# A change to a kernel

A Trainium2 kernel in raw Bass. Each change is traced through the code before it is run; then its result is given, and at the end why.

## The inputs

From the reference program:

~~~python
kernel_name = 'mk_conv_attn_hybrid_d4_conv_nhwc96_r4_de6c17'
~~~

The reference program's inputs, by name, type and shape:

~~~text
x: float32 [32, 56, 56, 24]
L0_conv_ln1_g: float32 [24]
L0_conv_ln1_b: float32 [24]
L0_conv_wq: float32 [24, 24]
L0_conv_wk: float32 [24, 24]
L0_conv_wv: float32 [24, 24]
L0_conv_wo: float32 [24, 24]
L0_conv_bo: float32 [24]
L0_conv_w1: float32 [24, 96]
L0_conv_b1: float32 [96]
L0_conv_w2: float32 [96, 24]
L0_conv_b2: float32 [24]
L0_conv_ln2_g: float32 [24]
L0_conv_ln2_b: float32 [24]
L1_conv_ln_w: float32 [24]
L1_conv_ln_b: float32 [24]
L1_conv_w_in: float32 [24, 96]
L1_conv_b_in: float32 [96]
L1_conv_conv_w: float32 [3, 3, 48, 24]
L1_conv_conv_b: float32 [24]
L2_attn_w1: float32 [48, 24]
L2_attn_bn1_gamma: float32 [48]
L2_attn_bn1_beta: float32 [48]
L2_attn_bn1_mean: float32 [48]
L2_attn_bn1_var: float32 [48]
L2_attn_r: float32 [48, 48]
L2_attn_i: float32 [48, 48]
L2_attn_rb: float32 [48]
L2_attn_ib: float32 [48]
L2_attn_w2: float32 [24, 48]
L2_attn_bn2_gamma: float32 [24]
L2_attn_bn2_beta: float32 [24]
L2_attn_bn2_mean: float32 [24]
L2_attn_bn2_var: float32 [24]
L2_ffn_W1: float32 [96, 24]
L2_ffn_b1: float32 [96]
L2_ffn_W2: float32 [24, 96]
L2_ffn_b2: float32 [24]
L3_attn_w1: float32 [48, 24]
L3_attn_bn1_gamma: float32 [48]
L3_attn_bn1_beta: float32 [48]
L3_attn_bn1_mean: float32 [48]
L3_attn_bn1_var: float32 [48]
L3_attn_r: float32 [48, 48]
L3_attn_i: float32 [48, 48]
L3_attn_rb: float32 [48]
L3_attn_ib: float32 [48]
L3_attn_w2: float32 [24, 48]
L3_attn_bn2_gamma: float32 [24]
L3_attn_bn2_beta: float32 [24]
L3_attn_bn2_mean: float32 [24]
L3_attn_bn2_var: float32 [24]
L3_ffn_W1: float32 [96, 24]
L3_ffn_b1: float32 [96]
L3_ffn_W2: float32 [24, 96]
L3_ffn_b2: float32 [24]
~~~

## The kernel

This version passes the check below. Parts that the changes do not touch are left out, as marked.

~~~python
import numpy as np
from contextlib import ExitStack
import concourse.bass as bass
from concourse import mybir
from concourse.alu_op_type import AluOpType as ALU
F32 = mybir.dt.float32
F16 = mybir.dt.float16
F8 = mybir.dt.float8e5
ACT = mybir.ActivationFunctionType
AX = mybir.AxisListType
B, HW, C = 32, 56, 24
NTOK = HW * HW
QI = 4
NQ = B // QI
RW = 32
WS, SHIFT, NH, DH = 7, 3, 3, 8
L = WS * WS
NW = HW // WS
TW = NW * L
HID = 96
HC = HID // RW
CI = 48
TR = 8
TT = TR * HW
NT = HW // TR
EPS = 1e-5
BIG = 1e30
LARGE = 3.4028234e38
AHEAD = 6
BLOCK = 64
PAIR = 2 * CI
YR = 64 + CI
VW = DH + 1
PADL = 64
STEPS = NW * NW // 2
SIDE = PADL + L
HEADS_OF = [(0, 1), (2, 0), (1, 2)]
PADW = HW + 2
KEEP = [("center", 128), ("variance", 128), ("hmask", 3), ("wo", 128),
        ("bo", 1), ("b2", 1), ("cb", 1), ("f3", 2 * HW)]
NBN = 2 * (QI * CI + 2 * RW + 1)
RAW = [("d1", 128), ("d2", 128), ("wq", 128), ("wk", 128), ("wv", 3 * QI * 2 * VW), ("w1", HC * 128),
# ... lines 43 to 48 left out
def offsets(table):
    at, out = 0, {}
    for name, n in table:
        out[name] = (at, n)
        at += n
    return out, at
KEEP_AT, KEEP_N = offsets(KEEP)
RAW_AT, RAW_N = offsets(RAW)
RAW_LOADED = RAW_AT["w2"][0]
LN_WIN1, LN_WIN2, LN_CONV, LN_FIRST = 0, 1, 2, 7
def LN_MIX(l):
    return 3 + 2 * l
def LN_FFN(l):
    return 4 + 2 * l
GROUPS, GROUP_AT = 2, [0, HW // 2]
CHUNKS = 4
CR = [HW // 2 // CHUNKS] * 2
CW = [n * HW for n in CR]
def chunk_rows(g, c):
    at = GROUP_AT[g] + CR[g] * c
    return slice(HW * at, HW * (at + CR[g]))
FFN_SLOTS = NT + 3
NP = 4
PR = HW // NP
PT = PR * HW
PH = PT // 2
def _tile_order():
    order = [(LN_WIN2, i) for i in range(NW)]
    order += [(LN_CONV, i) for i in range(NP)] + [(LN_MIX(0), i) for i in range(NP)]
    for l in range(2):
        for s in range(FFN_SLOTS):
            if s < NT:
                order.append((LN_FFN(l), s))
            if l == 0 and 0 <= s - 2 < NT:
                order.append((LN_MIX(1), s - 2))
            if l == 1 and s < NW:
                order.append((LN_WIN1, s))
    return order
LN_ORDER = _tile_order()
LN_N = len(LN_ORDER)
LN_AT = {t: k for k, t in enumerate(LN_ORDER)}
LN_AT.update({(LN_FIRST, i): i - NW for i in range(NW)})
def ln_count(q, k):
    return q * LN_N + NW + k + 1
def ln_width(which):
    return TW if which in (LN_FIRST, LN_WIN1, LN_WIN2) else TT
def in_pairs(which):
    return which in (LN_CONV, LN_MIX(0))
def two_before(k):
    return k >= 2 or -NW + 2 <= k < 0
def center_bank(k):
    which, i = LN_ORDER[k] if k >= 0 else (LN_FIRST, k + NW)
    if which == LN_FIRST:
        return 4 + i % 4
    if which == LN_WIN2:
        return 6
    assert not in_pairs(which)
    return {LN_MIX(1): 1, LN_WIN1: 1}.get(which, 0)
def variance_bank(k):
    which, i = LN_ORDER[k] if k >= 0 else (LN_FIRST, k + NW)
    if which == LN_FIRST:
        return 2 + i % 2
    assert not in_pairs(which)
    if which == LN_WIN2:
        return 7
    return {LN_MIX(1): 3, LN_WIN1: 3}.get(which, 2)
def user_before(bank, k):
    same = [j for j in range(0 if k >= 0 else -NW, k)
            if not (j >= 0 and in_pairs(LN_ORDER[j][0])) and bank(j) == bank(k)]
    return same[-1] if same else None
MLP_ORDER = [0, NW - 1] + list(range(1, NW - 1))
def rows_needed(i):
    rows = {(h - SHIFT) % HW // WS for h in range(PR * i, PR * i + PR)}
    return max(MLP_ORDER.index(w) for w in rows) + 1
def score_bank(k):
    return 2 if k < AHEAD and k % 2 else 0
def query_bank(u):
    return 6 if u else 5
def key_bank(u):
    return 7 if u else 4
def down_bank(i):
    return 6 + (i + 1) % 2
ST_H, ST_F1, ST_F2, ST_I1, ST_I2, ST_FFN = range(6)
FOLDS = 14
HALF = HW // 2 + 1
ST_STEPS = [HW // 4, CI // 4, FOLDS + 2, 2 * CI // 8, HW // 4, NT]
MIX_STEPS = sum(ST_STEPS[:ST_FFN])
LAYER_STEPS = sum(ST_STEPS)
def step_of(l, stage, j=0):
    return l * LAYER_STEPS + sum(ST_STEPS[:stage]) + j
def stage_of(n):
    n %= LAYER_STEPS
    for stage, steps in enumerate(ST_STEPS):
        if n < steps:
            return stage, n
        n -= steps
def bank_of(n):
    stage, j = stage_of(n)
    if stage in (ST_F1, ST_F2):
        return 2 * (j % 4)
    return j % 8
def step_before(n):
    stage, j = stage_of(n)
    deep = 4 if stage in (ST_F1, ST_F2) else 8
    return n - deep if j >= deep else None
def on_scalar(n):
    stage, j = stage_of(n)
    if stage == ST_F2:
        return j >= FOLDS
    return stage != ST_FFN and j % 2 == 0
def scalar_fills(n):
    return sum(on_scalar(i) for i in range(n))
def vector_fills(n):
    return n - scalar_fills(n)
FILLS = 2 * LAYER_STEPS
SC_FILLS, VE_FILLS = scalar_fills(FILLS), vector_fills(FILLS)
CHUNK = 6
def build_kernel(nc, x, keep, raw, g2, g4, out, nq=NQ):
    ctx = ExitStack()
    with ctx:
        def sb(name, shape, dt=F32):
            return ctx.enter_context(nc.sbuf_tensor(name, shape, dt))
        def sem(name):
            return ctx.enter_context(nc.semaphore(name))
# ... lines 173 to 177 left out
        f1_all = nc.dram_tensor("f1_all", (2, 121, CI * 2 * HW), F32, kind="Internal").ap()
# ... lines 179 to 207 left out
        ps = ctx.enter_context(nc.psum_tensor("ps", [128, 8, 512], F32))
        def K(name):
            at, n = KEEP_AT[name]
            return keep_sb[:, at:at + n]
        def R(name):
            at, n = RAW_AT[name]
            return area_h[:, at:at + n]
        xhc = xh[:, :].rearrange("p (w h) -> p w h", h=64)
        def part(area, at, *shape):
            n = int(np.prod(shape))
            v = area[:, at:at + n]
            if len(shape) == 2:
                v = v.rearrange("p (a b) -> p a b", b=shape[1])
            if len(shape) == 3:
                v = v.rearrange("p (a b c) -> p a b c", b=shape[1], c=shape[2])
            return v, at + n
# ... lines 224 to 239 left out
        def value_blocks(b, jj):
            base = ring[64 * jj:64 * jj + L, b, :, 32 * jj:32 * jj + 1]
            return bass.AP(base.tensor, base.offset,
                           [*base.ap[0:1], [NH * PADL, 2 * NW], [PADL + DH, NH], [1, DH]])
# ... lines 244 to 253 left out
        def zcols(a, c, m):
            at = 2 * HALF * (CI * a + c)
            return area_h[0:112, at:at + m]
# ... lines 257 to 300 left out
        half_folded = sem("back_half_clipped")
        extra, filled, sc_kept, ve_kept = (
            sem("input_pads_set"), sem("mixer_filled"), sem("mixer_kept_by_scalar"),
            sem("mixer_kept_by_vector"))
# ... lines 305 to 308 left out
        N_WIN, N_SETUP_VE = 33, 34
        block = ctx.enter_context(nc.Block())
        def pair_banks(i):
            return ps[:, 2 * i:2 * i + 2, 0:PH]
        def halves(v):
            return v.rearrange("p (c n) -> p c n", n=PH)
        @block.sync
        def _(sp):
# ... lines 317 to 319 left out
            def load(q):
                sp.dma_start(xw[:, :], x[bass.ds(q, 1), :, :].rearrange("a p n -> (a p) n")
                             ).then_inc(x_loaded, 16)
            def store(q):
                for a, b in ((0, NT - 1), (NT - 1, NT)):
                    sp.wait_ge(ffn_added, q * 2 * NT + NT + b)
                    for j in range(QI):
                        sp.dma_start(out[bass.ds(q, 1), C * j:C * j + C, TT * a:TT * b].rearrange("a p n -> (a p) n"),
                                     xs[RW * j:RW * j + C, TT * a:TT * b]).then_inc(stored, 16)
# ... lines 329 to 355 left out
            def load_transforms():
                for r in (0, 64):
                    sp.dma_start(g2_sb[r:r + HW, :, HW:3 * HW], g2[0:HW, 0:HALF, :]).then_inc(tables_loaded, 16)
                    sp.dma_start(g2_sb[r:r + HW, :, 0:HW], g2[64:64 + HW, 0:HALF, 0:HW]).then_inc(tables_loaded, 16)
                sp.wait_ge(gaps_zeroed, 1)
                for r in (0, 64):
                    for g in range(2):
                        sp.dma_start(g4_sb[r + HALF * g:r + HALF * (g + 1), :, g, :], g4[r:r + HALF, :, :]
                                     ).then_inc(tables_loaded, 16)
            def load_table(q, l):
                sp.dma_start(f1s[0:121, :, :], f1_all[l].rearrange("p (s n) -> p s n", n=2 * HW)
                             ).then_inc(table_loaded, 16)
            def write_max_rows(q):
                for t in range(NW):
                    sp.wait_ge(max_kept, q * NW + t + 1)
                    sp.wait_ge(q_masked, q * NW + t + 1)
                    for j in range(QI):
                        g, jj = j // 2, j % 2
                        sp.dma_start(
                            qm[RW * j + 28:RW * j + 29, t % 3, :, :].rearrange("p w (h n) -> p (w h) n", n=L),
                            mxt[NW * NH * g:NW * NH * g + NW * NH, t % 2, PADL * jj:PADL * jj + L]
                        ).then_inc(max_rows, 16)
            def tables(q, between):
                if q == 0:
                    sp.wait_ge(max_rows, NW * 64)
                    load_transforms()
                sp.wait_ge(attended, q * NW + NW)
                sp.wait_ge(table_stored, 2 * CI // CHUNK * 16)
                load_table(q, 0)
                sp.wait_ge(reordered, q * NW + NW)
                between()
                sp.wait_ge(filled, q * FILLS + step_of(0, ST_F2))
                load_table(q, 1)
            for q in range(nq - 1):
# ... lines 390 to 397 left out
        def _(gp):
            def zero_ring():
                gp.memset(area_z, 0.0).then_inc(pads_ready, 1)
            def zero_key_pads():
                gp.memset(qk[:, :, :, L:PADL], 0.0).then_inc(ring_ready, 1)
            def ones_in_ring():
                gp.sem_inc(passed_gp, 1)
                for jj in range(2):
                    r = slice(64 * jj, 64 * jj + L)
                    for h, c in ((0, 24), (1, 25), (2, 26), (0, 27)):
                        o = PADL * h + RW * jj + c
                        ins = gp.memset(ring[r, :, :, o:o + 1], 1.0)
                ins.then_inc(ring_ready, 1)
# ... lines 411 to 452 left out
            def input_pads():
                gp.memset(xhc[:, 1:HW, HW:64], 0.0)
                gp.memset(xhc[:, 0, HW + 1:64], 0.0)
                gp.tensor_copy(xhc[:, 0, HW:HW + 1], spike[:, :]).then_inc(extra, 1)
            def hidden_fp8(q, l):
                for i in range(NT):
                    k = l * NT + i
                    gp.wait_ge(f_relu, (q * 2 * NT + k + 1) * HC)
                    if k >= 2:
                        gp.wait_ge(f_down, q * 2 * NT + k - 1)
                    gp.sem_inc(passed_gp, 1)
                    gp.tensor_copy(hq8[:, i % 2, :, :], r16, saturate=False).then_inc(f_hid, 1)
            for q in range(nq):
# ... lines 466 to 474 left out
                for n_row, i in enumerate(MLP_ORDER):
                    gp.wait_ge(mlp_added, q * NW + n_row + 1)
                    gp.sem_inc(passed_gp, 1)
                    top = WS - SHIFT
                    rows = ((0, WS, WS * i + SHIFT),) if i < NW - 1 else (
                        (0, top, HW - top), (top, WS, 0))
                    cols = ((0, NW - 1, 0, WS, SHIFT), (NW - 1, NW, 0, top, HW - top),
# ... lines 482 to 489 left out
                input_pads()
                gp.wait_ge(filled, q * FILLS + step_of(0, ST_I1))
                gp.sem_inc(passed_gp, 1)
                input_pads()
                hidden_fp8(q, 0)
                gp.wait_ge(filled, q * FILLS + step_of(1, ST_I2))
                gp.sem_inc(passed_gp, 1)
                zero_ring()
# ... lines 498 to 505 left out
        def mixer_move(stage, j, n):
            bank = bank_of(n)
            if stage == ST_H:
                at = h1[0:121, 0:1, 4 * j:4 * j + 1]
                dst = bass.AP(at.tensor, at.offset, [*at.ap[0:1], [64, 2], [120, CI], [1, 4]])
                return dst, ps[0:121, bank, 0:4 * PAIR].rearrange("p (w a s) -> p a s w", a=2, s=CI)
            if stage == ST_F1:
                return (tt[0:120, :, :, 8 * j:8 * j + 8].rearrange("p r k (s g) -> p (r k) s g", g=2),
                        ps[0:120, bank:bank + 2, 0:TT].rearrange("p g (s n) -> p n s g", n=2 * HW))
            if stage == ST_F2:
                return (zz[j % 2][0:112, :, 0:HALF:HALF - 1].rearrange("p s k -> p k s"),
                        ps[0:112, bank, 0:2 * PAIR].rearrange("p (k s) -> p k s", k=2))
            if stage == ST_I1:
                c = 8 * (j // 2)
                return (vv[0:122, :, CI * (j % 2) + c:CI * (j % 2) + c + 8],
# ... lines 521 to 523 left out
        def folded(j, n):
            w = min(4, HALF - 2 - 4 * (j // 2))
            dst = zz[j % 2][0:112, :, 1 + 4 * (j // 2):1 + 4 * (j // 2) + w]
            src = ps[0:112, bank_of(n):bank_of(n) + 2, :].rearrange("p b (i s) -> p s (b i)", i=2)
            return dst, src[:, PAIR:2 * PAIR, 0:w], src[:, 0:PAIR, 0:w]
        @block.scalar
        def _(act):
            act.wait_ge(su_ve, 1)
            act.activation(R("var"), R("var"), ACT.Sqrt).then_inc(su_sc, 1)
            def square(q, which, i):
                k = LN_AT[which, i]
                w = ln_width(which)
                act.wait_ge(centered, ln_count(q, k))
                if two_before(k):
                    act.wait_ge(var_made, ln_count(q, k - 2))
                if in_pairs(which):
                    act.activation(halves(sq[:, k % 2, :]), pair_banks(i), ACT.Square).then_inc(squared, 1)
                    return
                act.activation(sq[:, k % 2, 0:w], ps[:, center_bank(k), 0:w], ACT.Square
                               ).then_inc(squared, 1)
            def invert(q, which, i):
# ... lines 545 to 547 left out
                if in_pairs(which):
                    w = PT
                    act.activation(halves(lv[:, k % 2, :]), pair_banks(i), ACT.Ln).then_inc(logged, 1)
                else:
                    act.activation(lv[:, k % 2, 0:w], ps[:, variance_bank(k), 0:w], ACT.Ln
                                   ).then_inc(logged, 1)
# ... lines 554 to 558 left out
            def norm(q, which):
                for i in range(NW + 1):
                    if i < NW:
                        square(q, which, i)
                    if i >= 1:
                        invert(q, which, i - 1)
# ... lines 565 to 613 left out
            def mlp(q):
                for u in range(2 * NW):
                    act.wait_ge(up_made, q * 2 * NW + u + 1)
                    if u >= 4:
                        act.wait_ge(down_made, q * NW + u // 2 - 1)
                    b = 2 * (u % 3)
                    act.activation(hid[0:HID, u % 4, :, :], ps[0:HID, b:b + 2, 0:TW], ACT.Gelu
                                   ).then_inc(geglu, 1)
# ... lines 622 to 648 left out
            def mixer(q, l):
                for st in range(ST_FFN):
                    for j in range(ST_STEPS[st]):
                        n = step_of(l, st, j)
                        if on_scalar(n):
                            act.wait_ge(filled, q * FILLS + n + 1)
                            dst, src = mixer_move(st, j, n)
                            act.activation(dst, src, ACT.Relu if st in (ST_H, ST_F2) else ACT.Copy
                                           ).then_inc(sc_kept, 1)
            def ffn(q, l):
                for s in range(FFN_SLOTS):
# ... lines 660 to 696 left out
        def _(ve):
            n_su, n_half = [0], [0]
            def su(ins):
                n_su[0] += 1
                ins.then_inc(su_ve, 1)
                ve.wait_ge(su_ve, n_su[0])
# ... lines 703 to 751 left out
            def scale(q, which, i, o, **kw):
                k = LN_AT[which, i]
                w = ln_width(which)
                ve.wait_ge(root, ln_count(q, k))
                a, b = ps[:, center_bank(k), 0:w], rs[:, k % 2, 0:w]
                if len(o.shape) == 3:
                    a, b = (v.rearrange("p (h w) -> p h w", w=o.shape[2]) for v in (a, b))
                if kw:
                    ve.sem_inc(passed_ve, 1)
                ve.tensor_tensor(o, a, b, ALU.mult, **kw).then_inc(normed, 1)
            def scale_pair(q, which, i, o):
                k = LN_AT[which, i]
                ve.wait_ge(root, ln_count(q, k))
                a, b = (v.rearrange("p (h w) -> p h w", w=HW)
                        for v in (xs[:, PT * i:PT * i + PT], rs[:, k % 2, :]))
                ve.tensor_tensor(o, a, b, ALU.mult).then_inc(normed, 1)
            def scale_conv(q, i):
                scale_pair(q, LN_CONV, i, pad[:, 1 + PR * i:1 + PR * (i + 1), 1:1 + HW])
            def scale_first(q, i):
                scale_pair(q, LN_MIX(0), i,
                           xhc[:, :, PR * i:PR * (i + 1)].rearrange("p w h -> p h w"))
            def scale_windows(q, which, i):
                scale(q, which, i, xh[:, TW * i:TW * i + TW])
            def scale_mix(q, l, i):
                scale(q, LN_MIX(l), i,
                      xhc[:, :, TR * i:TR * i + TR].rearrange("p w h -> p h w"))
# ... lines 778 to 837 left out
            def mlp(q):
                for i in range(NW):
                    ve.wait_ge(down_made, q * NW + i + 1)
                    row = MLP_ORDER[i]
                    sl = slice(TW * row, TW * row + TW)
                    ve.scalar_tensor_tensor(xw[:, sl], ps[:, down_bank(i), 0:TW], K("b2"), xw[:, sl],
                                            ALU.add, ALU.add).then_inc(mlp_added, 1)
# ... lines 845 to 861 left out
            def mixer(q, l):
                for st in range(ST_FFN):
                    for j in range(ST_STEPS[st]):
                        n = step_of(l, st, j)
                        if not on_scalar(n):
                            ve.wait_ge(filled, q * FILLS + n + 1)
                            if st == ST_F2:
                                dst, back, front = folded(j, n)
                                ve.tensor_scalar(dst, back, clip[:, 0:1], clip[:, 1:2], ALU.max, ALU.min
# ... lines 871 to 873 left out
                                ve.scalar_tensor_tensor(dst, front, 0.0, dst, ALU.max, ALU.add
                                                        ).then_inc(ve_kept, 1)
                                continue
                            dst, src = mixer_move(st, j, n)
                            if st == ST_H:
                                ins = ve.tensor_scalar(dst, src, 0.0, None, ALU.max)
                            else:
                                ins = ve.tensor_copy(dst, src)
                            ins.then_inc(ve_kept, 1)
            def ffn(q, l):
                o = l * (HC + 1)
                for s in range(FFN_SLOTS):
                    if s < NT:
                        n = step_of(l, ST_FFN, s)
                        ve.wait_ge(filled, q * FILLS + n + 1)
                        sl = slice(TT * s, TT * s + TT)
                        ve.scalar_tensor_tensor(xs[:, sl], ps[:, 7, 0:TT], bn_bias[:, l:l + 1],
                                                xs[:, sl], ALU.add, ALU.add).then_inc(ve_kept, 1)
                    if 0 <= s - 1 < NT:
                        scale(q, LN_FFN(l), s - 1, xq8[:, TT * (s - 1):TT * s], saturate=False)
# ... lines 894 to 930 left out
        def _(pe):
            def mm(o, a, b, start=True, stop=True):
                return pe.matmul(o, a, b, start=start, stop=stop)
            def blocks(bank, w, still, moving):
                for o in range(0, 128, BLOCK):
                    r = slice(o, o + BLOCK)
                    ins = mm(ps[r, bank, 0:w], still[r, r], moving[r, :])
                return ins
# ... lines 939 to 942 left out
            mm(ps[:, 1, 0:HC * 128], R("d2"), R("w1")).then_inc(su_pe, 1)
            mm(ps[0:CI, 1, HC * 128:HC * 128 + RW], R("win")[0:RW, :], R("d3")[0:RW, :]).then_inc(su_pe, 1)
            def conv_weights():
                pe.wait_ge(su_ve, N_WIN)
                mm(ps[:, 0, 0:9 * RW], R("d1")[0:CI, :], R("conv")[0:CI, :]).then_inc(su_pe, 1)
            def keep_busy(bank, n):
                for _ in range(n):
                    mm(ps[:, bank, 0:TT], K("center"), keep_sb[:, 0:TT])
            def center(q, which, i, src):
                k = LN_AT[which, i]
                w = ln_width(which)
                before = user_before(center_bank, k)
                if before is not None:
                    pe.wait_ge(normed, ln_count(q, before))
                blocks(center_bank(k), w, K("center"), src[:, w * i:w * i + w]).then_inc(centered, 1)
            def variance(q, which, i):
                k = LN_AT[which, i]
                w = ln_width(which)
                before = user_before(variance_bank, k)
                pe.wait_ge(squared, ln_count(q, k))
                if before is not None:
                    pe.wait_ge(logged, ln_count(q, before))
                blocks(variance_bank(k), w, K("variance"), sq[:, k % 2, 0:w]).then_inc(var_made, 1)
            def norm(q, which):
                for i in range(-2, NW):
                    if i == 1:
                        conv_weights()
                    if i + 2 < NW:
                        center(q, which, i + 2, xw)
                    if i >= 0:
                        variance(q, which, i)
                pe.wait_ge(su_ve, N_SETUP_VE)
                mm(ps[:, 0, 0:9 * RW], K("center"), wconv.rearrange("p t n -> p (t n)")).then_inc(su_pe, 1)
                mm(ps[:, 1, 0:2 * QI * CI], K("center"), mix1.rearrange("p l n -> p (l n)")).then_inc(su_pe, 1)
                pe.wait_ge(pads_ready, 3)
            def first_keys(q):
                xt = xh[:, 0:TW]
                blocks(key_bank(0), TW, wk, xt).then_inc(k_made, 1)
                blocks(query_bank(0), TW, wq, xt).then_inc(q_made, 1)
            def window_attention(q):
                def quadrants(bank, still, moving, w, dst):
                    for j in range(QI):
                        g, jj = j // 2, j % 2
                        r = slice(RW * j, RW * j + RW)
                        ins = mm(ps[PADL * jj:PADL * jj + PADL, bank + g, dst:dst + NH * L],
                                 still[r, w, :], moving[r, w, :])
                    return ins
                if q >= 1:
                    keep_busy(2, 3)
                pe.wait_ge(normed, q * LN_N + NW)
                if q == 0:
                    pe.wait_ge(su_ve, N_SETUP_VE + 2)
                pe.wait_ge(ring_ready, 2 * q + 2)
                if q >= 1:
                    pe.wait_ge(f_out, q * 2 * NT)
                for n in range(-8, STEPS + 4):
                    t, dw = n // 4, n % 4
                    k = n + AHEAD
                    if 0 <= k < STEPS:
                        u = k // 4
                        if k % 4 == 0:
                            pe.wait_ge(q_kept, q * NW + u + 1)
                            pe.wait_ge(k_masked, q * NW + u + 1)
                        if k > AHEAD:
                            pe.wait_ge(maxed, q * STEPS + k)
                        elif k >= 2:
                            pe.wait_ge(maxed, q * STEPS + k - 1)
                        pe.sem_inc(passed_pe, 1)
                        for i in range(2):
                            ins = quadrants(score_bank(k), qs[:, u % 2], km[:, u % 2], 2 * (k % 4) + i, NH * L * i)
                        ins.then_inc(scored, 1)
                    if 0 <= n < STEPS:
                        if dw == 0:
                            pe.wait_ge(max_rows, q * NW * 64 + 64 * t + 64)
                        if n >= 1:
                            pe.wait_ge(exped, q * STEPS + n)
                        else:
                            pe.wait_ge(maxed, q * STEPS + AHEAD)
                        pe.sem_inc(passed_pe, 1)
                        for i in range(2):
                            ins = quadrants(2, ks[:, t % 3], qm[:, t % 3], 2 * dw + i, NH * L * i)
                        ins.then_inc(cross, 1)
                    k = n - 1
                    if 0 <= k < STEPS:
                        u = k // 4
                        pe.wait_ge(exped, q * STEPS + k + 1)
                        if k % 4 == 0:
                            pe.wait_ge(v_kept, q * NW + u + 1)
                            if u >= 1:
                                pe.wait_ge(out_kept, q * NW + u)
                        for i in range(2):
                            w = 2 * (k % 4) + i
                            for h in range(NH):
                                for g in range(2):
                                    o = NH * L * i + L * h
                                    ins = mm(ps[PADL * g:PADL * g + PADL, 4, L * w:L * w + L],
                                             ring[0:SIDE, u % 2, 2 * w + g, PADL * h:PADL * h + PADL],
                                             pt[0:SIDE, k % 2, g, o:o + L], start=h == 0, stop=h == NH - 1)
                        ins.then_inc(weighed, 1)
                    if dw == 0 and 1 <= t + 2 < NW:
                        u = t + 2
                        xt = xh[:, TW * u:TW * u + TW]
                        if u >= 2:
                            pe.wait_ge(v_kept, q * NW + u - 1)
                        if t >= 3:
                            pe.wait_ge(logged, ln_count(q, LN_AT[LN_WIN2, t - 3]))
                        blocks(7, TW, wk, xt).then_inc(k_made, 1)
                        if u >= 2:
                            pe.wait_ge(max_kept, q * NW + u - 1)
                        if t >= 3:
                            pe.wait_ge(normed, ln_count(q, LN_AT[LN_WIN2, t - 3]))
                        blocks(6, TW, wq, xt).then_inc(q_made, 1)
                    if dw == 1 and 0 <= t - 1 < NW:
                        pe.wait_ge(out_kept, q * NW + t)
                        if t - 1 >= 1:
                            pe.wait_ge(attended, q * NW + t - 1)
                        blocks(5, TW, spread, osb[:, (t - 1) % 2, :]).then_inc(sum_spread, 1)
                    if dw == 1 and 0 <= t + 1 < NW:
                        u = t + 1
                        pe.wait_ge(k_kept, q * NW + min(u + 2, NW))
                        for w in range(NW):
                            for jj in range(2):
                                ins = mm(ps[PADL * jj:PADL * jj + L, 7, 2 * C * w:2 * C * w + 2 * C],
                                         xh[:, TW * u + L * w:TW * u + L * w + L], wv[:, jj, :])
                        ins.then_inc(v_made, 1)
                        pe.wait_ge(q_kept, q * NW + min(u + 2, NW))
                        pe.wait_ge(maxed, q * STEPS + 4 * u + 4)
                        mm(ps[0:2 * NW * NH, 6, 0:SIDE], mx[0:SIDE, u % 2, :], ident[0:SIDE, 0:SIDE]
                           ).then_inc(max_turned, 1)
                    if dw == 3 and 0 <= t - 1 < NW:
                        pe.wait_ge(out_normed, q * NW + t)
                        blocks(5, TW, K("wo"), osn[:, (t - 1) % 2, :]).then_inc(projected, 1)
                    if dw == 2 and 0 <= t - 2 < NW:
                        pe.wait_ge(attended, q * NW + t - 1)
                        if t + 1 < NW:
                            pe.wait_ge(max_kept, q * NW + t + 2)
                        center(q, LN_WIN2, t - 2, xw)
                    if dw == 3 and 0 <= t - 2 < NW:
                        if t + 1 < NW:
                            pe.wait_ge(v_kept, q * NW + t + 2)
                        variance(q, LN_WIN2, t - 2)
            def mlp(q):
                pe.wait_ge(w2_loaded, 16 * HC)
                for i in range(NW + 1):
                    if i < NW:
                        row = MLP_ORDER[i]
                        if i == 1:
                            keep_busy(4, 1)
                            pe.wait_ge(attended, q * NW + NW)
                            center(q, LN_WIN2, NW - 1, xw)
                            variance(q, LN_WIN2, NW - 1)
                            keep_busy(5, 2)
                        pe.wait_ge(normed, ln_count(q, LN_AT[LN_WIN2, row]))
                        for p in range(2):
                            u = 2 * i + p
                            if u >= 3:
                                pe.wait_ge(geglu, q * 2 * NW + u - 2)
                            pe.sem_inc(passed_pe, 1)
                            for jj in range(2):
                                r = slice(64 * p + RW * jj, 64 * p + RW * jj + RW)
                                ins = mm(ps[0:HID, 2 * (u % 3) + jj, 0:TW], w1[r, :],
                                         xh[r, TW * row:TW * row + TW])
                            ins.then_inc(up_made, 1)
                    if i >= 1:
                        i1 = i - 1
                        if i1 >= 2:
                            pe.wait_ge(mlp_added, q * NW + i1 - 1)
                        pe.wait_ge(geglu, q * 2 * NW + 2 * i1 + 2)
                        pe.sem_inc(passed_pe, 1)
                        for j in range(QI):
                            ins = mm(ps[RW * j:RW * j + RW, down_bank(i1), 0:TW], w2[:, :],
                                     hid[0:HID, (2 * i1 + j // 2) % 4, j % 2, :])
                        ins.then_inc(down_made, 1)
            def conv(q):
                def center_pair(which, i):
                    for p in range(2):
                        r = slice(64 * p, 64 * p + 64)
                        for c in range(2):
                            at = PT * i + PH * c
                            ins = mm(ps[64 * c:64 * c + 64, 2 * i + p, 0:PH], K("center")[r, r], xs[r, at:at + PH])
                    ins.then_inc(centered, 1)
                def variance_pair(which, i):
                    k = LN_AT[which, i]
                    pe.wait_ge(squared, ln_count(q, k))
                    for c in range(2):
                        r = slice(64 * c, 64 * c + 64)
                        for p in range(2):
                            ins = mm(ps[64 * p:64 * p + 64, 2 * i + c, 0:PH], K("variance")[r, r],
                                     sq[r, k % 2, PH * p:PH * p + PH])
                    ins.then_inc(var_made, 1)
                def center_conv(i):
                    pe.wait_ge(reordered, q * NW + rows_needed(i))
                    center_pair(LN_CONV, i)
                def tap(g, n):
                    dy, dx = n // 3, n % 3
                    pe.sem_inc(passed_pe, 1)
                    for c in range(CHUNKS):
                        h = GROUP_AT[g] + CR[g] * c + dy
                        for j in range(QI):
                            r = slice(RW * j, RW * j + RW)
                            ins = mm(ps[RW * c:RW * c + RW, 4 * g + j, 0:CW[g]].rearrange("p (h w) -> p h w", w=HW),
                                     wconv[r, n, :], pad[r, h:h + CR[g], dx:dx + HW], start=n == 0, stop=n == 8)
                    return ins
                def move(g):
                    pe.wait_ge(silued, (q * GROUPS + g + 1) * 2)
                    pe.sem_inc(passed_pe, 1)
                    for c in range(CHUNKS):
                        r = slice(RW * c, RW * c + RW)
                        for j in range(QI):
                            ins = mm(ps[RW * j:RW * j + RW, 4 * g + c, 0:CW[g]], ident[r, r], yc[g][r, j, :])
                        ins.then_inc(conv_moved, 1)
                def center_mix(i):
                    pe.wait_ge(conv_added, q * GROUPS * CHUNKS + max(CHUNKS, 2 * i + 2))
                    center_pair(LN_MIX(0), i)
                center_conv(0)
                center_conv(1)
                variance_pair(LN_CONV, 0)
                center_conv(2)
                variance_pair(LN_CONV, 1)
                pe.wait_ge(mlp_added, q * NW + NW)
                center_conv(3)
                pe.wait_ge(logged, ln_count(q, LN_AT[LN_CONV, 0]))
                keep_busy(0, 3)
                pe.wait_ge(border, q + 1)
                pe.wait_ge(normed, ln_count(q, LN_AT[LN_CONV, 1]))
                tap(0, 0)
                variance_pair(LN_CONV, 2)
                tap(0, 1)
                tap(0, 2)
                variance_pair(LN_CONV, 3)
                for n in range(3, 9):
                    if n == 6:
                        pe.wait_ge(normed, ln_count(q, LN_AT[LN_CONV, 2]))
                    ins = tap(0, n)
                ins.then_inc(conved, 1)
                pe.wait_ge(normed, ln_count(q, LN_AT[LN_CONV, 3]))
                for n in range(6):
                    tap(1, n)
                move(0)
                for n in range(6, 9):
                    ins = tap(1, n)
                ins.then_inc(conved, 1)
                center_mix(0)
                keep_busy(2, 3)
                center_mix(1)
                variance_pair(LN_MIX(0), 0)
                move(1)
                variance_pair(LN_MIX(0), 1)
                center_mix(2)
                center_mix(3)
                variance_pair(LN_MIX(0), 2)
                variance_pair(LN_MIX(0), 3)
            def mixer(q, l):
                def bank_free(n):
                    k = step_before(n)
                    if k is not None:
                        if on_scalar(k):
                            pe.wait_ge(sc_kept, q * SC_FILLS + scalar_fills(k + 1))
                        else:
                            pe.wait_ge(ve_kept, q * VE_FILLS + vector_fills(k + 1))
                def all_kept(n):
                    if scalar_fills(n):
                        pe.wait_ge(sc_kept, q * SC_FILLS + scalar_fills(n))
                    pe.wait_ge(ve_kept, q * VE_FILLS + vector_fills(n))
                f3 = K("f3").rearrange("p (r n) -> p r n", r=2)
                if l == 0:
                    pe.wait_ge(normed, ln_count(q, LN_AT[LN_MIX(0), 0]))
                keep_busy(5 if l else 1, 2 if l else 4)
                pe.wait_ge(normed, ln_count(q, LN_AT[LN_MIX(l), NT - 1 if l else NP - 1]))
                pe.wait_ge(extra, q * 2 + l + 1)
                for j in range(ST_STEPS[ST_H]):
                    n = step_of(l, ST_H, j)
                    bank_free(n)
                    pe.sem_inc(passed_pe, 1)
                    for i in range(4):
                        w = 4 * j + i
                        for g in range(2):
                            r = slice(64 * g, 64 * g + 64)
                            ins = mm(ps[r, bank_of(n), PAIR * i:PAIR * i + PAIR],
                                     xhc[r, w, :], mix1[r, l, PAIR * g:PAIR * g + PAIR])
                    ins.then_inc(filled, 1)
                all_kept(step_of(l, ST_F1))
                pe.wait_ge(table_loaded, q * 32 + l * 16 + 16)
                for j in range(ST_STEPS[ST_F1]):
                    n = step_of(l, ST_F1, j)
                    bank_free(n)
                    pe.sem_inc(passed_pe, 1)
                    for i in range(4):
                        c, o = 4 * j + i, 2 * HW * i
                        for g in range(2):
                            r = slice(64 * g, 64 * g + HW + 1)
                            ins = mm(ps[0:120, bank_of(n) + g, o:o + 2 * HW], h1[r, c, :], f1s[r, c, :])
                    ins.then_inc(filled, 1)
                all_kept(step_of(l, ST_F2))
                pe.wait_ge(tables_loaded, 16 * 8)
                def spectrum(k1, bank, o, moving):
                    for r in range(2):
                        for a in range(2):
                            rows = slice(64 * a, 64 * a + HW)
                            b = tt[rows, r, k1:HW - k1 + 1:HW - 2 * k1, :] if moving == 2 else tt[rows, r, k1, :]
                            ins = mm(ps[0:112, bank + 2 * a, o:o + moving * PAIR],
                                     g2_sb[rows, k1, HW - HW * r:3 * HW - HW * r], b, start=r == 0, stop=r == 1)
                            if r == 1:
                                yield ins
                for j in range(0, FOLDS, 2):
                    n = step_of(l, ST_F2, j)
                    bank_free(n)
                    bank_free(n + 1)
                    pe.sem_inc(passed_pe, 1)
                    last = min(4, HALF - 2 - 2 * j) - 1
                    for i in range(last + 1):
                        for ins in spectrum(2 * j + 1 + i, bank_of(n) + i // 2, 256 * (i % 2), 2):
                            if i == last:
                                ins.then_inc(filled, 1)
                n = step_of(l, ST_F2, FOLDS)
                bank_free(n)
                bank_free(n + 1)
                pe.sem_inc(passed_pe, 1)
                for ins in spectrum(0, bank_of(n), 0, 1):
                    pass
                for ins in spectrum(HALF - 1, bank_of(n), PAIR, 1):
                    ins.then_inc(filled, 1)
                all_kept(step_of(l, ST_I1))
                for j in range(ST_STEPS[ST_I1]):
                    n = step_of(l, ST_I1, j)
                    bank_free(n)
                    pe.sem_inc(passed_pe, 1)
                    for i in range(8):
                        c, o = 8 * (j // 2) + i, HW * i
                        mm(ps[0:64, bank_of(n), o:o + HW], zcols(j % 2, c, 64), f3[0:112, 0, :])
                        ins = mm(ps[64:122, bank_of(n), o:o + HW], zcols(j % 2, c, 2 * HALF), f3[0:112, 1, :])
                    ins.then_inc(filled, 1)
                all_kept(step_of(l, ST_I2))
                for j in range(ST_STEPS[ST_I2]):
                    n = step_of(l, ST_I2, j)
                    bank_free(n)
                    pe.sem_inc(passed_pe, 1)
                    for i in range(4):
                        n2, o = 4 * j + i, 2 * HW * i
                        b = g4_sb[:, n2, :, :].rearrange("p g h -> p (g h)")
                        mm(ps[0:64, bank_of(n), o:o + 2 * HW], vv[0:122, n2, 0:64], b)
                        ins = mm(ps[64:YR, bank_of(n), o:o + 2 * HW], vv[0:122, n2, CI:PAIR], b)
                    ins.then_inc(filled, 1)
                all_kept(step_of(l, ST_FFN))
            def ffn(q, l):
                for s in range(FFN_SLOTS):
                    if 0 <= s - 1 < NT:
                        variance(q, LN_FFN(l), s - 1)
                    if s < NT:
                        if s >= 3:
                            pe.wait_ge(f_out, q * 2 * NT + l * NT + s - 2)
                        elif s >= 1:
                            pe.wait_ge(ve_kept, q * VE_FILLS + vector_fills(step_of(l, ST_FFN, s)))
                        for g in range(2):
                            for a in range(2):
                                o = 64 * g + RW * a
                                ins = mm(ps[o:o + RW, 7, 0:TT], mix2[:, l, RW * a:RW * a + RW],
                                         yy[0:YR, g, TT * s:TT * s + TT])
                        ins.then_inc(filled, 1)
                    if l == 1 and s == NT + 1 and q + 1 < nq:
                        pe.wait_ge(normed, ln_count(q, LN_AT[LN_WIN1, 0]))
                        pe.wait_ge(f_half, (q + 1) * 2 * NT * HC)
                        first_keys(q + 1)
                    if l == 0 and 0 <= s - 3 < NT:
                        variance(q, LN_MIX(1), s - 3)
                    if l == 1 and 0 <= s - 1 < NW:
                        variance(q, LN_WIN1, s - 1)
                    if 0 <= s - 2 < NT:
                        i = s - 2
                        k = q * 2 * NT + l * NT + i
                        if s < NT:
                            pe.wait_ge(ve_kept, q * VE_FILLS + vector_fills(step_of(l, ST_FFN, s) + 1))
                        else:
                            pe.wait_ge(f_out, k)
                        pe.wait_ge(f_hid, k + 1)
                        pe.sem_inc(passed_pe, 1)
                        for m in range(HC):
                            ins = mm(ps[:, 7, 0:TT], ffn2[:, l, m, :], hq8[:, i % 2, m, :],
                                     start=m == 0, stop=m == HC - 1)
                        ins.then_inc(f_down, 1)
                    if 0 <= s - 1 < NT:
                        i = s - 1
                        k = q * 2 * NT + l * NT + i
                        if i == 0:
                            keep_busy(4, 2)
                        pe.wait_ge(normed, ln_count(q, LN_AT[LN_FFN(l), i]))
                        for m in range(HC):
                            if i >= 1:
                                pe.wait_ge(f_half, (k - 1) * HC + m + 1)
                            pe.sem_inc(passed_pe, 1)
                            mm(ps[:, 4 + m, 0:TT], ffn1[:, l, m, :], xq8[:, TT * i:TT * i + TT]
                               ).then_inc(f_up, 1)
                    if s < NT:
                        pe.wait_ge(ve_kept, q * VE_FILLS + vector_fills(step_of(l, ST_FFN, s) + 1))
                        center(q, LN_FFN(l), s, xs)
                    if l == 0 and s > NT:
                        keep_busy(4, 1)
                    if l == 0 and 0 <= s - 2 < NT:
                        pe.wait_ge(ffn_added, q * 2 * NT + s - 1)
                        center(q, LN_MIX(1), s - 2, xs)
                    if l == 1 and s < NW:
                        if s == 0:
                            pe.wait_ge(x_loaded, q * 16 + 32)
                        center(q, LN_WIN1, s, xw)
            pe.wait_ge(x_loaded, 16)
            norm(0, LN_FIRST)
            pe.wait_ge(normed, NW)
            first_keys(0)
            for q in range(nq):
                window_attention(q)
                mlp(q)
                conv(q)
                for l in range(2):
                    mixer(q, l)
                    ffn(q, l)
def _pack(table, parts):
    at, n = offsets(table)
    a = np.zeros((128, n), np.float32)
    for name, (o, w) in at.items():
        p = parts[name]
        a[:p.shape[0], o:o + w] = p.reshape(p.shape[0], w)
    return a
def _blocks(a, rows, cols, cw):
    o = np.zeros((QI, RW, a.shape[1], QI, cw), np.float32)
    for j in range(QI):
        o[j, :rows, :, j, :cols] = a[:rows, :, :cols]
    return o.reshape(QI * RW, a.shape[1], QI * cw)
def _column(v, n=QI):
    o = np.zeros((n, RW), np.float32)
    o[:, :C] = v
    return o.reshape(-1, 1)
def _gain(g, b):
    o = np.zeros((RW, RW), np.float32)
    o[range(RW), range(RW)] = 1
    o[range(C), range(C)] = g
    o[:C, 28] = b
    return o
def _constants():
    c = {}
    m = np.eye(RW)
    m[:C, :C] -= 1.0 / C
    c["center"] = np.kron(np.eye(QI), m)
    m = np.zeros((RW, RW))
    m[:C, :C] = 1.0 / C
    m[28, :C] = EPS
    m[28, C:] = 1.0
    c["variance"] = np.kron(np.eye(QI), m)
    c["istack"] = np.tile(np.eye(L), (2, 1))
    c["ident"] = np.eye(2 * L)
    p = np.arange(128)
    c["qmask"] = (p[:, None] // RW % 2 == np.arange(2)).astype(float)
    c["hmask"] = ((p[:, None] % RW // DH == np.arange(NH)) | (p[:, None] % RW >= C)).astype(float)
    half = (p[:2 * L, None] // L == np.arange(2)).astype(float)
    c["half"] = half
    c["vmask"] = np.repeat(half, VW, axis=1)
    a = 2 * np.pi * np.outer(np.arange(HW), np.arange(HW)) / HW
    c["f1"] = np.stack([np.r_[np.cos(a), np.sin(a)], np.r_[-np.sin(a), np.cos(a)]], 1)
    c["f3"] = np.stack([np.r_[np.cos(a), -np.sin(a)], np.r_[np.sin(a), np.cos(a)]], 1)
    w, k1, k2 = np.ogrid[:HW, :HW, :HW]
    a = 2 * np.pi * (w * (k1 + HW * k2) % NTOK) / NTOK
    g2 = np.zeros((120, HW, 2, HW))
    g2[:HW, :, 0], g2[64:, :, 0] = np.cos(a) / HW, np.sin(a) / HW
    g2[:HW, :, 1], g2[64:, :, 1] = -np.sin(a) / HW, np.cos(a) / HW
    g2[HW, :, 0], g2[HW + 1, :, 1] = 1, 1
    k1, n2, n1 = np.ogrid[:HW, :HW, :HW]
    a = 2 * np.pi * (k1 * (n2 + HW * n1) % NTOK) / NTOK
    g4 = np.zeros((120, HW, HW))
    g4[:HW], g4[64:] = np.cos(a) / HW, -np.sin(a) / HW
    m28 = np.zeros((QI, RW, QI, CI))
    m28[range(QI), 28, range(QI)] = 1
    c["m28"] = m28.reshape(128, -1)
    c["block"] = (p[:, None] // RW == np.arange(QI)).astype(float)
    f = lambda v: np.asarray(v, np.float32)
    return {k: f(v) for k, v in c.items()}, f(g2.reshape(120, HW, 2 * HW)), f(g4)
def kernel(**inputs):
    import concourse.bacc as bacc
    from concourse.bass_utils import run_bass_kernel_spmd as run
    a = {k: np.asarray(v) for k, v in inputs.items()}
    c, g2, g4 = _constants()
    p = dict(c)
    x = np.roll(a["x"], (-SHIFT, -SHIFT), (1, 2)).reshape(NQ, QI, NW, WS, NW, WS, C)
    xa = np.zeros((NQ, QI, RW, NW, NW, WS, WS), np.float32)
    xa[:, :, :C] = x.transpose(0, 1, 6, 2, 4, 3, 5)
    region = np.zeros((NW, WS), int)
    region[-1, WS - SHIFT:] = 1
    group = 2 * region[:, None, :, None] + region[None, :, None, :]
    for f in range(4):
        xa[:, :, C + f] = group == f
    xa[:, :, 28] = 1
    xa = xa.reshape(NQ, 128, NTOK)
    d1 = _gain(a["L0_conv_ln1_g"], a["L0_conv_ln1_b"])
    d2 = _gain(a["L0_conv_ln2_g"], a["L0_conv_ln2_b"])
    p["d1"], p["d2"] = (np.ascontiguousarray(_blocks(d[:, None, :], RW, RW, RW)) for d in (d1, d2))
    wq, wk, wo = (np.zeros((RW, 1, RW), np.float32) for _ in range(3))
    wq[:C, 0, :C], wk[:C, 0, :C], wo[:C, 0, :C] = (a["L0_conv_" + n] for n in ("wq", "wk", "wo"))
    for f in range(4):
        for h in range(4):
            wq[C + f, 0, C + h] = f == h
            wk[C + f, 0, C + h] = 0.0 if f == h else -BIG
    p["wq"], p["wk"], p["wo"] = (_blocks(w, RW, RW, RW) for w in (wq, wk, wo))
    wv = np.zeros((RW, 3, 2, VW), np.float32)
    for t, heads in enumerate(HEADS_OF):
        for u, h in enumerate(heads):
            wv[:C, t, u, :DH] = a["L0_conv_wv"][:, DH * h:DH * h + DH]
            wv[28, t, u, DH] = 1
    p["wv"] = _blocks(wv.reshape(RW, 3, 2 * VW), RW, 2 * VW, 2 * VW)
    w1 = np.zeros((RW, HC, RW), np.float32)
    w1[:C] = a["L0_conv_w1"].reshape(C, HC, RW)
    w1[28] = a["L0_conv_b1"].reshape(HC, RW)
    p["w1"] = _blocks(w1, RW, RW, RW)
    p["w2"] = _blocks(a["L0_conv_w2"].reshape(HC, RW, C).transpose(1, 0, 2), RW, C, RW)
    p["bo"], p["b2"] = _column(a["L0_conv_bo"]), _column(a["L0_conv_b2"])
    win = np.zeros((RW, CI), np.float32)
    win[:C], win[28] = a["L1_conv_w_in"][:, :CI], a["L1_conv_b_in"][:CI]
    p["win"], p["d3"] = win, _gain(a["L1_conv_ln_w"], a["L1_conv_ln_b"])
    conv = np.zeros((CI, 9, RW), np.float32)
    conv[:, :, :C] = a["L1_conv_conv_w"].reshape(9, CI, C).transpose(1, 0, 2)
    p["conv"], p["cb"] = conv, _column(a["L1_conv_conv_b"])
    for n, fill in (("gamma", 0), ("beta", 0), ("mean", 0), ("var", 1)):
        v = np.full((128, NBN), fill, np.float32)
        for l in range(2):
            bn = "L%d_attn_bn%%d_%s" % (l + 2, n)
            v[:, l * QI * CI:(l + 1) * QI * CI] = np.tile(a[bn % 1], QI)
            o = 2 * QI * CI + l * 2 * RW
            for j in range(2):
                v[:, o + RW * j:o + RW * j + C] = a[bn % 2]
            v[:, NBN - 2 + l].reshape(QI, RW)[:, :C] = a[bn % 2]
        p[n] = v
    fb = np.zeros((128, 2, HC + 1), np.float32)
    for l in range(2):
# ... lines 1473 to 1481 left out
        p[f"R{l}"] = np.tile(np.repeat(np.stack([rd, idg]), HW, axis=0), (1, 2))
# ... lines 1483 to 1487 left out
        fb[:, l, :HC] = np.tile(a[t + "b1"].reshape(HC, RW).T, (QI, 1))
# ... lines 1489 to 1492 left out
    args = [nc.dram_tensor(n, v.shape, F32, kind="ExternalInput").ap() for n, v in arrays.items()]
    args.append(nc.dram_tensor("y_out", (NQ, QI * C, NTOK), F32, kind="ExternalOutput").ap())
# ... lines 1495 to 1499 left out
~~~

## The check

Each version is built for the chip and then run in the instruction-level simulator with its race detector on. The run must end, and the outputs must be finite and agree with the reference within bounds. A version can fail by a data race, a semaphore race, a deadlock, NaN or inf, wrong values, a read of memory that it has not written, or a refusal by the build. The simulator fills memory that was never written with NaN and refuses most reads of bytes that still belong to an earlier tile.

## Change 1, to the kernel above

~~~diff
--- before.py
+++ after.py
@@ -1070,6 +1070,8 @@
                         mm(ps[0:2 * NW * NH, 6, 0:SIDE], mx[0:SIDE, u % 2, :], ident[0:SIDE, 0:SIDE]
                            ).then_inc(max_turned, 1)
                     if dw == 3 and 0 <= t - 1 < NW:
+                        if t == NW:
+                            keep_busy(4, 1)
                         pe.wait_ge(out_normed, q * NW + t)
                         blocks(5, TW, K("wo"), osn[:, (t - 1) % 2, :]).then_inc(projected, 1)
                     if dw == 2 and 0 <= t - 2 < NW:
@@ -1233,6 +1235,8 @@
                             r = slice(64 * g, 64 * g + HW + 1)
                             ins = mm(ps[0:120, bank_of(n) + g, o:o + 2 * HW], h1[r, c, :], f1s[r, c, :])
                     ins.then_inc(filled, 1)
+                bank_free(step_of(l, ST_F2, 0))
+                keep_busy(bank_of(step_of(l, ST_F2, 0)), 1)
                 all_kept(step_of(l, ST_F2))
                 pe.wait_ge(tables_loaded, 16 * 8)
                 def spectrum(k1, bank, o, moving):
@@ -1262,6 +1266,8 @@
                     pass
                 for ins in spectrum(HALF - 1, bank_of(n), PAIR, 1):
                     ins.then_inc(filled, 1)
+                bank_free(step_of(l, ST_I1, 0))
+                keep_busy(bank_of(step_of(l, ST_I1, 0)), 1)
                 all_kept(step_of(l, ST_I1))
                 for j in range(ST_STEPS[ST_I1]):
                     n = step_of(l, ST_I1, j)
@@ -1335,8 +1341,8 @@
                     if s < NT:
                         pe.wait_ge(ve_kept, q * VE_FILLS + vector_fills(step_of(l, ST_FFN, s) + 1))
                         center(q, LN_FFN(l), s, xs)
-                    if l == 0 and s > NT:
-                        keep_busy(4, 1)
+                    if l == 0 and s >= NT:
+                        keep_busy(0, 1)
                     if l == 0 and 0 <= s - 2 < NT:
                         pe.wait_ge(ffn_added, q * 2 * NT + s - 1)
                         center(q, LN_MIX(1), s - 2, xs)
~~~

### Trace

1. Hunks in order.
 - window_attention: at `dw == 3`, `t == NW`, adds `keep_busy(4, 1)`, one matmul into `ps[:, 4, 0:448]`.
 - mixer, F1 to F2: adds `bank_free(step_of(l, ST_F2, 0))` and a dummy matmul into that step's bank, ahead of `all_kept`.
 - mixer, F2 to I1: the same for `ST_I1`.
 - ffn: with l == 0 the dummy moves from bank 4 to bank 0, and from `s > NT` to `s >= NT`.

2. Operands. `keep_busy` uses `K("center")` and `keep_sb[:, 0:TT]`. TT = 8*56 = 448. KEEP_N = 128+128+3+128+1+1+1+112 = 502, so the slice fits; 448 fp32 fit the 512 of a bank. The constants are those earlier calls read. The operands are legal.

3. Hunk 1. n runs -8..35, so t = 8, dw = 3 is n = 35. Does anything still read bank 4? Its last writer is `weighed` at k = 31, n = 32. At n = 33 PE executes `pe.wait_ge(out_kept, q * NW + t)` with t = 8, the count of all eight keeps. The same counter guards reuse of bank 4 (`out_kept, q * NW + u`). The next writers, mlp's own `keep_busy(4, 1)` and u = 2, are on PE, whose matmuls complete in program order according to the Trainium skill's TensorE page. The copying lines are left out, but the printed protocol covers them.

4. Hunk 4. Slots run 0..9, NT = 7, so the dummies come at s = 7, 8, 9. Bank 0 is `center_bank` of LN_FFN; its last writer is center of s = 6. Its readers are the square and the vector `scale`. At s = 7, i = 6, PE has already passed `pe.wait_ge(normed, ln_count(q, LN_AT[LN_FFN(l), i]))`, and scale follows square through squared, var_made, logged and root (the invert and ffn bodies are partly left out). LN_MIX(1) uses banks 1 and 3, the up matmuls 4 to 6, the down matmul 7. Bank 0 is idle, so this hunk closes.

5. Hunk 2. ST_STEPS = [14, 12, 16, 12, 14, 7]; F1 begins at n = 14, F2 at 26. What does `bank_free(26)` wait for? `step_before` returns `n - deep if j >= deep else None`, and j = 0, deep = 4, so it is None. No wait is issued. `bank_of(26)` = 0, so a matmul writes `ps[:, 0, 0:448]` at once.

6. Who used bank 0 last? F1 banks are `2 * (j % 4)` and the next one: j = 8 fills banks 0 and 1 (n = 22), j = 9 banks 2 and 3, j = 10 banks 4 and 5, j = 11 banks 6 and 7. Step 22 is moved by `on_scalar` (j even): an activation reading `ps[0:120, bank:bank + 2, 0:TT]`, then `sc_kept`.

7. Has PE waited for that keep? The first F1 trips, j = 0..3, wait for nothing; j = 4 waits step 14. The last trips: j = 10 waits on step 20, `scalar_fills(21)` = 7 + 4 = 11; j = 11 waits on step 21, on vector, `vector_fills(22)` = 11. Step 22 needs sc_kept q*SC_FILLS + 12. Does the vector wait imply it? Vector's step 21 waits on `filled` only in the printed branch, not on scalar's step 22. `all_kept(26)` asks `scalar_fills(26)` = 13, but it stands after the new matmul. So the scalar read of bank 0, partitions 0 to 119, and the PE write to all 128 partitions are unordered. The PSUM page of the Trainium skill says TensorE writing and ScalarE reading one bank and quadrant raise a collision, and the bytes overlap too.

8. Could j = 9, 10, 11 always outlast the move? That would be timing; no semaphore provides it, so the pair stays open to a race detector.

9. Hunk 3. I1 begins at n = 42, j = 0: `bank_free` is again None, bank 0. F2's fold j = 12 (n = 38) has `bank_of` 0; vector reads it through `folded`, width min(4, 29-2-24) = 3, in banks 0 and 1. PE's latest waits are for j = 10 and 11: `vector_fills(38)` = 38 - 13 = 25. Step 38 needs 26. `all_kept(42)` comes later. A second open pair, this time PE against Vector.

10. Weighing: hunks 1 and 4 hold. The first fault met is in q = 0, l = 0 at the F1 to F2 boundary: an empty `bank_free` lets the dummy matmul overwrite bank 0 while scalar's move of step 22 is not ordered before it; the I1 boundary repeats it. No wait is made impossible, so no hang is expected. The forecast is a data race on PSUM bank 0.

Verdict before the run: it fails with a data race (chance of passing: 4 in 100).

### Result

The version failed with a data race.

~~~text
PsumBankConflict: PSUM bank conflict (core 0): PE WRITE(ps) and the earlier Activation READ(ps) both use PSUM bank 0, partitions 0-31, and nothing orders them: the earlier instruction is Activation instruction #193 and engine PE is only synchronized with Activation instructions through #192.
Prior Instruction I-2320 : ACT Activation wait:S[mixer_filled]>=23 out=[dt.float32@area_ty_set+64:[[12096, 120], [96, 112], [1, 8]]] in=[dt.float32@ps_set:[[4096, 120], [1, 112], [112, 4], [512, 2]], 0, 1, 0] func=ActivationFunctionType.Copy  update:S[mixer_kept_by_scalar]++1
Current Instruction I-17364 :  PE Matmult out=[dt.float32@ps_set:[[4096, 128], [1, 448]]] in=[dt.float32@keep_sb_set:[[502, 128], [1, 448]], dt.float32@keep_sb_set:[[502, 128], [1, 128]]] start_tensor_calc=True stop_tensor_calc=True tile_size=(128, 128) tile_position=(0, 0) 
~~~

## Trying a fix

Steps 5 to 7 found this. `mixer_filled>=23` and output offset 64 = 8*8 identify Activation #193 as step 22's F1 move; PE is synchronized only through #192. Step 9 names the same slip on vector's step 38. Each dummy needs its bank's last keep.

~~~diff
--- before.py
+++ after.py
@@ -1236,5 +1236,5 @@
                             ins = mm(ps[0:120, bank_of(n) + g, o:o + 2 * HW], h1[r, c, :], f1s[r, c, :])
                     ins.then_inc(filled, 1)
-                bank_free(step_of(l, ST_F2, 0))
+                pe.wait_ge(sc_kept, q * SC_FILLS + scalar_fills(step_of(l, ST_F1, ST_STEPS[ST_F1] - 4) + 1))
                 keep_busy(bank_of(step_of(l, ST_F2, 0)), 1)
                 all_kept(step_of(l, ST_F2))
@@ -1267,5 +1267,5 @@
                 for ins in spectrum(HALF - 1, bank_of(n), PAIR, 1):
                     ins.then_inc(filled, 1)
-                bank_free(step_of(l, ST_I1, 0))
+                pe.wait_ge(ve_kept, q * VE_FILLS + vector_fills(step_of(l, ST_F2, FOLDS - 2) + 1))
                 keep_busy(bank_of(step_of(l, ST_I1, 0)), 1)
                 all_kept(step_of(l, ST_I1))
~~~

In q = 0, l = 0 the new waits ask for 12 scalar keeps and 26 vector keeps, covering steps 22 and 38, the last readers of bank 0. Both fills precede the waits on PE, so no cycle arises. The later `all_kept` calls already ask for at least as much. Hunks 1 and 4 rest on `out_kept` and `normed`; the remaining risk is a left-out reader of bank 4. Chance of passing: 91 in 100.

The patched version passed the check.

The run confirms both ordered dummies together; the patched version was not run on a chip. The fold of step 38 reads bank 0 twice, and only its second instruction is printed with `ve_kept`; the run raised no complaint about the first read, by `tensor_scalar`. The patch cures the fault: PE awaits exactly the last keep that covers bank 0, no more. All four hunks stay. It gives up only the dummies' overlap with those last bank 0 moves, steps 22 and 38. The forecast's remark about a reader of bank 4 is a doubt over left-out lines, not a finding.

## Why change 1 failed

The rule is in `step_before`, which returns `n - deep if j >= deep else None`: it looks back only within its own stage, so `bank_free` at j = 0 orders nothing against the stage before. Before the change, `all_kept` stood ahead of PE's next write to bank 0 at both boundaries and supplied that order.

The fault could also show on a chip: the Trainium skill's PSUM page says such an overlap raises an error and mostly gives wrong reads, and the dummy may also overwrite values not yet moved.

The trace in hindsight. The forecast of a data race on bank 0 was right. Step 5 decided it, with "No wait is issued"; steps 6 and 7 hold, naming the reader and the missing count. The result settles the doubt of step 8: the checker wants an ordering, and the time taken by j = 9 to 11 gives none. The second pair of step 9 recounts correctly, but no run reported it, since the first race ended the run; the patched version orders it as well. Step 3 rested partly on left-out copying lines, and step 4 partly on the left-out parts of invert and ffn; the patched version keeps both of those hunks and passes.

To carry over. When a PSUM write, such as a dummy matmul, is placed ahead of a stage's full wait, evaluate the helper meant to free its bank at that index: one that looks back only within its own stage returns no wait for the stage's first steps, so the previous stage's last reader of that bank must be covered by a wait that the writing engine has already passed, or by one that is added.
